# A change to a kernel

A Trainium2 kernel in raw Bass. Each change is traced through the code before it is run; then its result is given, and at the end why.

## The inputs

The reference program's inputs, by name, type and shape:

~~~text
x: float32 [8, 56, 128]
ctx_1024: float32 [8, 1500, 128]
L0_xattn_sa_ln_g: float32 [128]
L0_xattn_sa_ln_b: float32 [128]
L0_xattn_sa_in_w: float32 [384, 128]
L0_xattn_sa_in_b: float32 [384]
L0_xattn_sa_out_w: float32 [128, 128]
L0_xattn_sa_out_b: float32 [128]
L0_xattn_ca_q_ln_g: float32 [128]
L0_xattn_ca_q_ln_b: float32 [128]
L0_xattn_ca_kv_ln_g: float32 [128]
L0_xattn_ca_kv_ln_b: float32 [128]
L0_xattn_ca_in_w: float32 [384, 128]
L0_xattn_ca_in_b: float32 [384]
L0_xattn_ca_out_w: float32 [128, 128]
L0_xattn_ca_out_b: float32 [128]
L0_xattn_moe_ln_g: float32 [128]
L0_xattn_moe_ln_b: float32 [128]
L0_xattn_router_w: float32 [8, 128]
L0_xattn_router_b: float32 [8]
L0_xattn_e_fc1_w: float32 [8, 512, 128]
L0_xattn_e_fc1_b: float32 [8, 512]
L0_xattn_e_fc2_w: float32 [8, 128, 512]
L0_xattn_e_fc2_b: float32 [8, 128]
L1_xattn_Wq: float32 [128, 128]
L1_xattn_bq: float32 [128]
L1_xattn_Wk: float32 [128, 128]
L1_xattn_bk: float32 [128]
L1_xattn_Wv: float32 [128, 128]
L1_xattn_bv: float32 [128]
L1_xattn_Wo: float32 [128, 128]
L1_xattn_bo: float32 [128]
L1_xattn_ln_gamma: float32 [128]
L1_xattn_ln_beta: float32 [128]
~~~

## The kernel

This version passes the check below. Parts that the changes do not touch are left out, as marked.

~~~python
from contextlib import ExitStack
import numpy as np
import concourse.bass as bass
from concourse import mybir
ALU = mybir.AluOpType
ACT = mybir.ActivationFunctionType
AX = mybir.AxisListType
F32 = mybir.dt.float32
BF16 = mybir.dt.bfloat16
B, L, D, T = 8, 56, 128, 1500
H, DH = 16, 8
E, DFF = 8, 512
EPS = 1e-5
N = B * L
TT, TP = 4, 112
PAIRS = H // 2
PR = 2 * DH
K_PART = (0, 0, 0, 1, 1, 2)
Q_PART = (0, 1, 2, 0, 1, 0)
TERMS = len(K_PART)
SROWS = TERMS * PR
MROWS = 2
KROWS = SROWS + MROWS
PC = 2 * L
KC = 125
NCH = T // KC
STEPS = NCH
HSTEP = STEPS // 2
TPAD = KC * (NCH - 1) + 128
THIRD = T // 3
CPT = NCH // 3
VW = 9
VCOLS = 160
SCALE = float(DH) ** -0.5
TILES = PAIRS * 3
CPE = DFF // D
FC1_AHEAD = 2
CHUNKS = E * CPE
HT, HN = TT // 2, N // 2
PTB = 4
WB = 3
N_LN = 5
RB0, TRI0 = 3 * D, 3 * D + E
K_STEP, V_STEP, BACK_STEP, FORTH_STEP, CTX_STEP = 0, 4, 7, 11, STEPS - 3
Q2_STEP, Q1_STEP = 1, 10
START_TILES = 18
def spread_tiles(own, per):
    tiles = [(0, j) for j in range(TILES - own, TILES)] + [(1, j) for j in range(TILES)]
    assert sum(per) == len(tiles)
    return [tiles[sum(per[:k]):sum(per[:k + 1])] for k in range(STEPS)]
STEP_TILES = spread_tiles(0, (3, 3, 3, 2, 2, 2, 2, 2, 1, 1, 2, 1))
OWN_MX_STEP, NEXT_MX_STEP = 1, 6
FIRST_TILES = spread_tiles(TILES - START_TILES, (3, 3, 3, 3, 2, 2, 3, 3, 2, 2, 2, 2))
FIRST_OWN_MX_STEP, FIRST_NEXT_MX_STEP = 3, 8
OUT_AT, LN_AT, ROUTER_AT, GATES_AT, B2_AT = (5, 10), (6, 10), (6, 11), (7, 9), (7, 11)
LN5_AT, Q2_AT = (0, 10), (1, 10)
SPLIT2_AT = ((1, 11), (2, 0), (2, 1))
TERNARY_AT = ((4, 5), (4, 6), (4, 7), (4, 9), (4, 10), (4, 11), (5, 4), (5, 5), (5, 6), (5, 7), (5, 9))
TAIL_BACK, TAIL_FORTH, TAIL_OUT, TAIL_LN, TAIL_ROUTER, TAIL_GATES, TAIL_B2 = 1, 3, 5, 9, 11, 18, 20
TAIL_EXP, V0_PLACE = 15, 10
V0_LN, V0_Q, V0_MAX = 4, 6, 21
V0_TILES = {i: ((2 * (i - 13), 2 * (i - 13) + 1) if i < 19 else (i - 7,)) for i in range(13, CHUNKS - 1)}
SA_STEPS = B + 4
SA_PIECES = {1: (("t", 0, 0), ("t", 0, 1)), 2: (("t", 0, 2),), 3: (("k", 0, 0),), 4: (("k", 0, 1),),
             5: (("k", 0, 2),), 7: (("t", 1, 0),), 8: (("t", 1, 1),), 9: (("t", 1, 2),)}
class Unit:
    def __init__(self, s, it, c):
        self.s, self.it, self.c = s, it, c
        self.par = c % 2
        self.u = c if it is None else it * 2 + c
    def __add__(self, d):
        return Unit(self.s, self.it, self.c + d)
    def exists(self):
        return 0 <= self.c < B
    def later(self, d):
        g = B * self.s + self.c + d
        return Unit(g // B, None, g % B) if g < 2 * B else None
    def first(self):
        return self.s == 0 and self.c == 0
    def tiles(self, k):
        if not (self + 1).exists():
            return []
        return FIRST_TILES[k] if self.first() else STEP_TILES[k]
    def mx_steps(self):
        return (FIRST_OWN_MX_STEP, FIRST_NEXT_MX_STEP) if self.first() else (OWN_MX_STEP, NEXT_MX_STEP)
    def count(self, per, off):
        base = (B * self.s + self.c) * per + off
        return base if self.it is None else self.it * (2 * per) + base
    def pass_par_count(self, per, off):
        base = self.c // 2 * per + off
        return base if self.it is None else self.it * per + base
    def par_count(self, per, off):
        base = (B // 2 * self.s + self.c // 2) * per + off
        return base if self.it is None else self.it * per + base
def wait(eng, sem, value):
    if not isinstance(value, int) or value > 0:
        eng.wait_ge(sem, value)
def run_windows(s, window):
    for u in range(B):
        window(Unit(s, None, u))
OUT_PARTS = (range(TT), range(0, HT), range(HT, TT), range(0, HT), range(HT, HT + 1), range(HT + 1, TT))
OUT_LAYER = (0, 1, 1, 2, 2, 2)
OUT_MISC = (1, 3, 4)
def token_tiles(n):
    return range(TT) if n < 2 else range(HT * (n % 2), HT * (n % 2 + 1))
def build_kernel(nc, x_in, ctx_in, ctxT_in, watt_in, vec_in, rows_in, rwT_in, w1T_in, w2T_in, b2_in,
                 ident_in, mask_in, out):
    with ExitStack() as ctx:
        def sb(name, shape, dt=F32):
            return ctx.enter_context(nc.sbuf_tensor(name, shape, dt))
        def sem(name):
            return ctx.enter_context(nc.semaphore(name))
        ST = ctx.enter_context(nc.psum_tensor("ST", [128, 2, 2, 512], F32))
        SM = ctx.enter_context(nc.psum_tensor("SM", [128, 2, 512], F32))
        PO = ctx.enter_context(nc.psum_tensor("PO", [128, 512], F32))
        MI = ctx.enter_context(nc.psum_tensor("MI", [128, 512], F32))
        MX = [ST[0:MROWS * 4, k % 2, 0, 4 * PC:4 * PC + L].bitcast(BF16) for k in (NEXT_MX_STEP, OWN_MX_STEP)]
        MX_APART = MI[0:MROWS * 4, 0:L].bitcast(BF16)
        OT = ST[:, FORTH_STEP % 2, 1, 4 * PC:4 * PC + L]
# ... lines 120 to 155 left out
        PT = pts[:].rearrange("p (b c n) -> p b c n", b=PTB, c=2)
# ... lines 157 to 190 left out
        K_BANKS = (ST[:, 0, 0], ST[:, 0, 1], MI)
        def tile_bank(j, banks):
            if j % banks < banks - 2:
                return ST[0:PC, 1, j % banks, 0:THIRD]
            return SM[0:PC, j % 2, 0:THIRD]
        def bias_q(layer):
            return vec[:, WB * layer:WB * layer + 1]
        def bias_k(layer):
            return vec[:, WB * layer + 1:WB * layer + 2]
        def bias_v(layer):
            return vec[:, WB * layer + 2:WB * layer + 3]
        def ln_vec(n, which):
            at = 3 * WB + 2 * n + which
            return vec[:, at:at + 1]
        LN_SA, LN_CAQ, LN_CAKV, LN_MOE, LN_L1 = range(N_LN)
        X_LN = (LN_SA, LN_CAQ, LN_MOE, LN_MOE, LN_L1, LN_L1)
# ... lines 207 to 236 left out
        qst_ready, sm_full, sm_red, nmx_ready, m1_ready, mparts_ready, mx_full, mx_evac = (
            sem("qst_ready"), sem("sm_full"), sem("sm_red"), sem("nmx_ready"), sem("m1_ready"),
            sem("mparts_ready"), sem("mx_full"), sem("mx_evac"))
# ... lines 240 to 253 left out
        def _(sp):
# ... lines 255 to 258 left out
            def load_ctx(n):
                if n.it is not None or n.c >= 2:
                    sp.wait_ge(xt_full, (n + -2).count(3, 3))
                src = ctx_in[bass.ds(n.u, 1)].rearrange("a (p c) d -> (a p) c d", c=NCH)
                sp.dma_start(cx[n.par][:], src).then_inc(ld_ctx[n.par], 16)
            def load_xT(n):
                sp.wait_ge(vp_full, (n + -2).count(3, 3))
                src = ctxT_in[bass.ds(n.u, 1)].rearrange("a d t -> (a d) t")
                sp.dma_start(xT[n.par][:], src).then_inc(ld_xT[n.par], 16)
# ... lines 268 to 276 left out
            def load_expert(e):
                w1 = w1T_in[bass.ds(e, 1)].rearrange("a i f -> (a i) f")
                w2 = w2T_in[bass.ds(e, 1)].rearrange("a f c d -> (a f) c d")
                sp.dma_start(w1s[e], w1).then_inc(ld_exp[e], 16)
                sp.dma_start(w2s[e], w2).then_inc(ld_exp[e], 16)
            def load_qall(n):
                cols = slice(0, N) if n == 0 else slice(HN * (n - 1), HN * n)
                for part, ready in enumerate((q1_ready, q2_ready, q3_ready)):
                    sp.wait_ge(ready, n + 1)
                    for t in range(TERMS):
                        if Q_PART[t] == part:
                            sp.dma_start(qall[t:SROWS:TERMS, :, cols], qsplit[:, part, cols]
                                         ).then_inc(qall_loaded, 16)
# ... lines 290 to 294 left out
            def restack(n, half):
                split = n.count(3, 3)
                if n.s or n.it is not None or n.c >= 2:
                    sp.wait_ge(st_full, (n + -2).count(STEPS, HSTEP * (half + 1)))
                sp.wait_ge(k3_done, split)
                for t in range(TERMS):
                    sp.dma_start(kst[n.par][t:SROWS:TERMS, 4 * half:4 * half + 4, 0:T],
                                 ksplit[n.par][64 * half:64 * half + 64, K_PART[t], :]
                                 ).then_inc(kst_loaded[half][n.par], 16)
            def place(n, half):
                if n.s == 0 and n.c == 1:
                    sp.wait_ge(qall_loaded, 16 * TERMS)
                if n.s == 1 and n.c in (1, B // 2):
                    sp.wait_ge(qall_loaded, 16 * TERMS * (2 + n.c // (B // 2)))
                if n.s or n.c >= 2:
                    sp.wait_ge(st_full, (n + -2).count(STEPS, HSTEP * (half + 1)))
                pairs = slice(4 * half, 4 * half + 4)
                for hh in range(2):
                    rows_of = slice(hh * DH * TERMS, (hh + 1) * DH * TERMS)
                    sp.dma_start(qst[n.par][rows_of, pairs, L * hh:L * (hh + 1)],
                                 qall[rows_of, pairs, L * n.c:L * (n.c + 1)]).then_inc(q_placed[half][n.par], 16)
# ... lines 316 to 347 left out
            restack(v0 + 1, 1)
            sp.wait_ge(pv_done, Unit(0, None, B - 1).count(STEPS, STEPS))
            for e in range(5, E):
                load_expert(e)
# ... lines 352 to 372 left out
            def spread_q(b):
                pool.wait_ge(sa_q, 1)
                wait(pool, sa_sm_full, b - 1)
                nc.gpsimd.tensor_tensor(
                    qbd[:, b % 2], q_sa[:, L * b:L * (b + 1)].unsqueeze(1).broadcast_to([128, H, L]),
                    mask[:, 0:H].unsqueeze(2).broadcast_to([128, H, L]), ALU.mult).then_inc(sa_qbd, 1)
            def token_rstd(n):
                pool.wait_ge(xvar_ready, n + 1)
                ts = token_tiles(n)
                t = slice(ts[0], ts[-1] + 1)
                nc.gpsimd.tensor_tensor(xrstd[:, t], xvar[:, t], half_neg[0:TP, t], ALU.pow).then_inc(xrstd_ready, 1)
            def ctx_rstd(n):
                pool.wait_ge(cvar_ready, n.count(1, 1))
                nc.gpsimd.tensor_tensor(crstd[n.par][:], cvar[n.par][:], half_neg[0:KC, 0:NCH], ALU.pow).then_inc(crstd_ready, 1)
            def ctx_normalise(n, thirds=range(3)):
                pool.wait_ge(crstd_ready, n.count(1, 1))
                for i in thirds:
                    for c in range(CPT * i, CPT * (i + 1)):
                        last = nc.gpsimd.tensor_scalar(cx[n.par][:, c], cx[n.par][:, c], cmv[n.par][:, c, 0:1],
                                                       crstd[n.par][:, c:c + 1], ALU.subtract, ALU.mult)
                    last.then_inc(cn_ready, 1)
            def k_rest(n, i):
                wait(pool, k3_done, n.count(3, i - 2))
                pool.wait_ge(k_evac, n.count(6, 2 * i + 2))
                c = slice(THIRD * i, THIRD * (i + 1))
                nc.gpsimd.tensor_tensor(kr[:, c], kf[:, c], ksplit[n.par][:, 0, c], ALU.subtract).then_inc(kr_done, 1)
            def k_third_part(n, i):
                pool.wait_ge(k2_done, n.count(3, i + 1))
                c = slice(THIRD * i, THIRD * (i + 1))
                nc.gpsimd.tensor_tensor(ksplit[n.par][:, 2, c], kr[:, c], ksplit[n.par][:, 1, c],
                                        ALU.subtract).then_inc(k3_done, 1)
            def gates_exp(h):
                pool.wait_ge(gexp_in, h + 1)
                t = slice(HT * h, HT * (h + 1))
                nc.gpsimd.tensor_tensor(gates[:, t], euler[:, t], lg[:, t], ALU.pow).then_inc(gexp_done, 1)
            def k_parts(n, ln_unit, between=None):
                k_rest(n, 0)
                k_rest(n, 1)
                if between is not None:
                    between()
                k_third_part(n, 0)
                k_rest(n, 2)
                k_third_part(n, 1)
                k_third_part(n, 2)
                if ln_unit is not None:
                    ctx_rstd(ln_unit)
# ... lines 419 to 467 left out
        def _(act):
            def evac_sa_v():
                for i in range(2):
                    act.wait_ge(sa_vp_full, i + 1)
                    if i == 0:
                        act.wait_ge(v_ones, 1)
                    dst = vaug_sa[:, 4 * i:4 * i + 4, 0:H * VW].rearrange("k b (h c) -> k b h c", c=VW)[:, :, :, 0:DH]
                    nc.scalar.activation(dst, ST[0:L, 0, i].rearrange("k (b h c) -> k b h c", b=4, c=DH),
                                         ACT.Copy).then_inc(sa_v_evac, 1)
            def evac_xT(n, thirds=range(3)):
                for i in thirds:
                    act.wait_ge(xt_full, n.count(3, i + 1))
                    if i == 0 and (n.it is not None or n.c >= 2):
                        act.wait_ge(vp_full, (n + -2).count(3, 3))
                    nc.scalar.activation(xT[n.par][:, THIRD * i:THIRD * (i + 1)], MI[:, 0:THIRD], ACT.Identity,
                                         bias=ln_vec(LN_CAKV, 1), scale=ln_vec(LN_CAKV, 0)).then_inc(xt_evac, 1)
            def evac_k(n, i, bank=MI):
                act.wait_ge(kp_full, n.count(3, i + 1))
                if i == 0:
                    for half in range(2):
                        wait(act, kst_loaded[half][n.par], n.par_count(16 * TERMS, 0))
                wait(act, kr_done, n.count(3, i - 2))
                c = slice(THIRD * i, THIRD * (i + 1))
                nc.scalar.activation(kf[:, c], bank[:, 0:THIRD], ACT.Identity, bias=bias_k(n.s + 1)).then_inc(k_evac, 1)
                nc.scalar.activation(ksplit[n.par][:, 0, c], bank[:, 0:THIRD], ACT.Identity,
                                     bias=bias_k(n.s + 1)).then_inc(k_evac, 1)
            def evac_v(n, i):
                act.wait_ge(vp_full, n.count(3, i + 1))
                if i == 0:
                    if n.s == 0 and n.c < 2:
                        act.wait_ge(v_ones, 2)
                    else:
                        act.wait_ge(pv_done, (n + -2).count(STEPS, STEPS))
                dst = vaug[n.par][:, CPT * i:CPT * (i + 1), 0:H * VW].rearrange(
                    "k b (h c) -> k b h c", c=VW)[:, :, :, 0:DH]
                nc.scalar.activation(dst, MI[0:KC, :].rearrange("k (b h c) -> k b h c", b=CPT, c=DH),
                                     ACT.Copy).then_inc(v_evac, 1)
            def evac_mx(n, half):
                act.wait_ge(mx_full, n.count(2, half + 1))
                prev = n + -1
                if n.s or n.it is not None or n.c >= 1:
                    act.wait_ge(shift_loaded[half][prev.par], prev.par_count(16, 16))
                bank = MX_APART if n.s == 1 and n.c == 0 and half == 0 else MX[half]
                nc.scalar.activation(mrow[:, half, :], bank, ACT.Copy
                                     ).then_inc(mx_evac, 1)
            def shift(n, half):
                act.wait_ge(mx_evac, n.count(2, half + 1))
                act.dma_start(qst[n.par][SROWS:KROWS, 4 * half:4 * half + 4, 0:PC], mrow[:, half, :]
                              ).then_inc(shift_loaded[half][n.par], 16)
            def exp_step(n, k):
                act.wait_ge(st_full, n.count(STEPS, k + 1))
                wait(act, pv_done, n.count(STEPS, k + 1 - PTB))
                nc.scalar.activation(PT[:, k % PTB], ST[:, k % 2, :, 0:4 * PC], ACT.Exp, scale=SCALE
                                     ).then_inc(exp_done, 1)
            def evac_po(n):
                act.wait_ge(pv_done, n.count(STEPS, STEPS))
                nc.scalar.activation(po[:], PO[:, 0:2 * PC], ACT.Copy).then_inc(po_evac, 1)
            def evac_on(n, bank=OT):
                act.wait_ge(ld_vec, 16)
                act.wait_ge(ont_full, n.count(1, 1))
                nc.scalar.activation(attnT[:, bass.ds(n.u * L, L)], bank, ACT.Identity,
                                     bias=bias_v(n.s + 1)).then_inc(ont_evac, 1)
# ... lines 530 to 551 left out
            def start_pass():
                first = Unit(0, None, 0)
                for i in range(3):
                    evac_v(first, i)
                evac_xT(first + 2, (0, 1))
                evac_mx(first, 0)
                shift(first, 0)
                evac_xT(first + 2, (2,))
# ... lines 560 to 566 left out
            def evac_piece(kind, unit, third):
                n = Unit(0, None, unit)
                if kind == "t":
                    evac_xT(n, (third,))
                else:
                    evac_k(n, third)
# ... lines 573 to 601 left out
            def gelu(h, i):
                g = CHUNKS * h + i
                act.wait_ge(fc1_full, g + 1)
                wait(act, fc2_step, g + 1 - CPE)
                nc.scalar.activation(h1[:, i % CPE], ST[:, 0, i % 2, 0:HN], ACT.Gelu,
                                     bias=vec[:, B1_AT + i:B1_AT + i + 1]).then_inc(gelu_done, 1)
# ... lines 608 to 624 left out
        def _(dve):
# ... lines 626 to 643 left out
            def token_normalise(n):
                dve.wait_ge(xrstd_ready, n + 1)
                for t in token_tiles(n):
                    last = nc.vector.tensor_scalar(xn[:, t], xt[:, t], xmv[:, t, 0:1], xrstd[:, t:t + 1],
                                                   ALU.subtract, ALU.mult)
                last.then_inc(xn_ready, 1)
            def token_gain(n):
                dve.wait_ge(lnt_full, n + 1)
                if n == 0:
                    dve.wait_ge(ld_vec, 16)
                cols = slice(TP * token_tiles(n)[0], TP * (token_tiles(n)[-1] + 1))
                src = SM[:, 0, 0:N] if n < 2 else MI[:, 0:HN]
                nc.vector.tensor_scalar(hT[:, cols], src, ln_vec(X_LN[n], 0), ln_vec(X_LN[n], 1),
                                        ALU.mult, ALU.add).then_inc(hT_ready, 1)
            def split_q(n, parts=range(3)):
                c = slice(0, N) if n == 0 else slice(HN * (n - 1), HN * n)
                src, layer = (SM[:, 0, 0:N], 1) if n == 0 else (MI[:, 0:HN], 2)
                if 0 in parts:
                    dve.wait_ge(qp_full, n + 1)
# ... lines 663 to 676 left out
            def ctx_stats(n, chunks):
                if chunks[0] == 0:
                    dve.wait_ge(ld_ctx[n.par], n.par_count(16, 16))
                for c in chunks:
                    last = nc.vector.bn_stats(cstat[:, c], cx[n.par][:, c])
                if chunks[-1] == NCH - 1:
                    last.then_inc(cstat_ready, 1)
            def ctx_aggregate(n):
                for c in range(NCH):
                    last = nc.vector.bn_aggr(cmv[n.par][:, c], cstat[:, c])
                last.then_inc(cmv_ready, 1)
                dve.wait_ge(cmv_ready, n.count(1, 1))
                nc.vector.tensor_scalar(cvar[n.par][:], cmv[n.par][:, :, 1], EPS, None, ALU.add).then_inc(cvar_ready, 1)
            def ctx_normalise(n, thirds=range(3)):
                dve.wait_ge(crstd_ready, n.count(1, 1))
                for i in thirds:
                    for c in range(CPT * i, CPT * (i + 1)):
                        last = nc.vector.tensor_scalar(cx[n.par][:, c], cx[n.par][:, c], cmv[n.par][:, c, 0:1],
                                                       crstd[n.par][:, c:c + 1], ALU.subtract, ALU.mult)
                    last.then_inc(cn_ready, 1)
            def k_second_part(n, i):
                dve.wait_ge(kr_done, n.count(3, i + 1))
                c = slice(THIRD * i, THIRD * (i + 1))
                nc.vector.tensor_copy(ksplit[n.par][:, 1, c], kr[:, c]).then_inc(k2_done, 1)
            def reduce_tile(n, j, banks=2):
                dve.wait_ge(sm_full, n.count(TILES, j + 1))
                nc.vector.tensor_reduce(mxp[:, j // 3, j % 3:j % 3 + 1], tile_bank(j, banks), AX.X,
                                        ALU.max).then_inc(sm_red, 1)
            def max_parts(n, half):
                dve.wait_ge(sm_red, n.count(TILES, TILES // 2 * (half + 1)))
                nc.vector.tensor_reduce(nmx[:], mxp[:, 4 * half:4 * half + 4], AX.X, ALU.max, negate=True
                                        ).then_inc(nmx_ready, 1)
                wait(dve, mx_full, n.count(2, half))
                dve.wait_ge(nmx_ready, n.count(2, half + 1))
                nc.vector.tensor_copy(mparts[:, 0], nmx[:]).then_inc(m1_ready, 1)
                dve.wait_ge(m1_ready, n.count(2, half + 1))
                nc.vector.tensor_tensor(mparts[:, 1], nmx[:], mparts[:, 0], ALU.subtract).then_inc(mparts_ready, 1)
            def place_q(n, half):
                if half == 0:
                    dve.wait_ge(qall_loaded, 16 * TERMS * (n.s + 1))
                    dve.wait_ge(ld_member, 32)
                if n.s:
                    dve.wait_ge(st_full, (n + -2).count(STEPS, HSTEP * (half + 1)))
                pairs = slice(4 * half, 4 * half + 4)
                for hh in range(2):
                    last = nc.vector.tensor_scalar(
                        qst[n.par][0:SROWS, pairs, L * hh:L * (hh + 1)], qall[:, pairs, bass.ds(n.u * L, L)],
                        member[:, hh:hh + 1], None, ALU.mult)
                last.then_inc(qst_ready, 1)
            def normalise(back, full, rden_sem, done, full_at, rden_at, par):
                dve.wait_ge(full, full_at)
                heads = back[0:L, 0:H * VW].rearrange("q (h x) -> q h x", x=VW)
                nc.vector.reciprocal(rden[:], heads[:, :, DH]).then_inc(rden_sem, 1)
                dve.wait_ge(rden_sem, rden_at)
                nc.vector.tensor_tensor(on[:, par], heads[:, :, 0:DH],
                                        rden[:].unsqueeze(2).broadcast_to([L, H, DH]), ALU.mult).then_inc(done, 1)
            def normalise_unit(n):
                normalise(MI, pot_full, rden_ready, norm_done, n.count(1, 1), n.count(1, 1), n.par)
            def add_projection(n):
                dve.wait_ge(op_full, n + 1)
                ts = OUT_PARTS[n]
                t = slice(ts[0], ts[-1] + 1)
                bank = MI if n in OUT_MISC else PO
                nc.vector.tensor_tensor(xt[:, t], xt[:, t],
                                        bank[0:TP, 0:D * len(ts)].rearrange("p (t d) -> p t d", d=D),
                                        ALU.add).then_inc(x_added, 1)
            def router_ranks(h):
# ... lines 744 to 755 left out
                nc.vector.tensor_tensor(cmp[:, 1, t], other, mine, ALU.is_equal)
                nc.vector.tensor_reduce(top[:, 0, t], lg[:, t], AX.X, ALU.max).then_inc(cmp_ready, 1)
                dve.wait_ge(cmp_ready, 3 * h + 1)
                eq = cmp[:, 1, t].rearrange("p t e f -> p t (e f)")
# ... lines 760 to 769 left out
            def router_gates(h):
                t = slice(HT * h, HT * (h + 1))
                dve.wait_ge(gexp_done, h + 1)
                dve.wait_ge(rank_ready, h + 1)
                nc.vector.tensor_tensor(gates[:, t], gates[:, t], rank[:, t], ALU.mult).then_inc(gate_step, 1)
                dve.wait_ge(gate_step, 3 * h + 1)
                nc.vector.tensor_reduce(top[:, 1, t], gates[:, t], AX.X, ALU.add).then_inc(gate_step, 1)
                dve.wait_ge(gate_step, 3 * h + 2)
                nc.vector.reciprocal(top[:, 2, t], top[:, 1, t]).then_inc(gate_step, 1)
                dve.wait_ge(gate_step, 3 * h + 3)
                nc.vector.tensor_tensor(gates[:, t], gates[:, t], top[:, 2, t].unsqueeze(2).broadcast_to([TP, HT, E]),
                                        ALU.mult).then_inc(gates_ready, 1)
            def copy_gates(h):
                dve.wait_ge(gt_full, h + 1)
                nc.vector.tensor_copy(gT[:, HN * h:HN * (h + 1)], MI[0:E, 0:HN]).then_inc(gT_ready, 1)
            def add_b2(h):
                t = slice(HT * h, HT * (h + 1))
                dve.wait_ge(b2_full, h + 1)
                nc.vector.tensor_tensor(xt[:, t], xt[:, t], MI[0:TP, 0:HT * D].rearrange("p (t d) -> p t d", d=D),
                                        ALU.add).then_inc(b2_added, 1)
            def add_expert(h, e):
                dve.wait_ge(fc2_step, CHUNKS * h + CPE * (e + 1))
                if e == 0:
                    dve.wait_ge(gates_ready, h + 1)
                    dve.wait_ge(b2_added, h + 1)
                wait(dve, expert_added, E * h + e)
                for t in range(HT):
                    tile = HT * h + t
                    last = nc.vector.scalar_tensor_tensor(
                        out=xt[:, tile], in0=ST[0:TP, 1, e % 2, D * t:D * (t + 1)], scalar=gates[:, tile, e:e + 1],
                        in1=xt[:, tile], op0=ALU.mult, op1=ALU.add)
                last.then_inc(expert_added, 1)
            def ternary_weights(m):
                if m == 0:
                    dve.wait_ge(gam_ready, 1)
                    nc.vector.tensor_scalar(thr[:, 0], gam[:], EPS, 0.5, ALU.add, ALU.mult)
                    nc.vector.tensor_scalar(thr[:, 1], gam[:], EPS, -0.5, ALU.add, ALU.mult).then_inc(thr_ready, 1)
                if 1 <= m <= 4:
                    w = m - 1
                    dve.wait_ge(thr_ready, 1)
                    nc.vector.tensor_scalar(wt[:, 0, w], watt[:, 2, w], thr[:, 0, w:w + 1], None, ALU.is_gt)
                    nc.vector.tensor_scalar(wt[:, 1, w], watt[:, 2, w], thr[:, 1, w:w + 1], None, ALU.is_lt
                                            ).then_inc(tern1, 1)
                if m == 5:
                    dve.wait_ge(tern1, 4)
                    nc.vector.tensor_tensor(wt[:, 0], wt[:, 0], wt[:, 1], ALU.subtract).then_inc(tern2, 1)
                if 6 <= m <= 9:
                    w = m - 6
                    dve.wait_ge(tern2, 1)
                    nc.vector.scalar_tensor_tensor(out=wt[:, 1, w], in0=wt[:, 0, w], scalar=gam[:, w:w + 1],
                                                   in1=watt[:, 2, w], op0=ALU.mult, op1=ALU.subtract).then_inc(tern3, 1)
                if m == 10:
                    dve.wait_ge(tern3, 4)
                    nc.vector.tensor_tensor(watt[:, 2], watt[:, 2], wt[:, 1], ALU.add).then_inc(wq_ready, 1)
            def window(n):
                nxt, k_unit = n + 1, n.later(2)
                ln_unit = n + 4 if n.s == 0 and (n + 4).exists() else None
                if not nxt.exists():
                    max_parts(n, 1)
                for k in range(STEPS):
                    tiles = n.tiles(k)
                    if tiles:
                        reduce_tile(n + tiles[0][0], tiles[0][1])
                        if k == 0 and not n.first():
                            max_parts(n, 1)
                    if k == BACK_STEP + 1 and (n + -1).exists():
                        normalise_unit(n + -1)
                    if nxt.exists():
                        for ahead, j in tiles[1:]:
                            reduce_tile(n + ahead, j)
                            if not ahead and j == TILES - 1:
                                max_parts(n, 1)
                        if (1, TILES // 2 - 1) in tiles:
                            max_parts(nxt, 0)
                    if 0 <= k - K_STEP - 1 < 3 and k_unit is not None:
                        k_second_part(k_unit, k - K_STEP - 1)
                    if n.s == 0 and (n.c, k) in TERNARY_AT:
                        ternary_weights(TERNARY_AT.index((n.c, k)))
                    if n.s == 0 and (n.c, k) == OUT_AT:
                        add_projection(1)
                    if n.s == 0 and (n.c, k) == (5, 11):
                        token_stats(2)
                    if n.s == 0 and (n.c, k) == (6, 9):
                        token_normalise(2)
                    if n.s == 0 and (n.c, k) == LN_AT:
                        token_gain(2)
                    if n.s == 0 and (n.c, k) == (7, 0):
                        router_ranks(0)
                    if n.s == 0 and (n.c, k) == (7, 5):
                        router_gates(0)
                    if n.s == 0 and (n.c, k) == GATES_AT:
                        copy_gates(0)
                    if n.s == 1 and (n.c, k) == (0, 4):
                        token_stats(5)
                    if n.s == 1 and (n.c, k) == (0, 9):
                        token_normalise(5)
                    if n.s == 1 and (n.c, k) == (0, 11):
                        token_gain(5)
                    if n.s == 1 and (n.c, k) in SPLIT2_AT:
                        split_q(2, (SPLIT2_AT.index((n.c, k)),))
                    if n.s == 1 and (n.c, k) == (7, 5):
                        add_projection(3)
                    if n.s == 1 and (n.c, k) == (7, 11):
                        add_projection(4)
                    if ln_unit is not None:
                        if k in (5, 6, 7, 8):
                            ctx_stats(ln_unit, range(3 * (k - 5), 3 * (k - 4)))
# ... lines 877 to 896 left out
            for i in range(SA_STEPS):
                if i < B:
                    dve.wait_ge(sa_sm_full, i + 1)
                    wait(dve, sa_sub, i)
                    scores = SM[0:PC, 0, 0:N].rearrange("q (p k) -> q p k", p=PAIRS)
                    nc.vector.tensor_reduce(nmx_sa[:], scores, AX.X, ALU.max, negate=True).then_inc(sa_max, 1)
                    dve.wait_ge(sa_max, i + 1)
                    wait(dve, sa_tp_full, i - 1)
# ... lines 905 to 935 left out
            ctx_aggregate(u0 + 3)
            first = u0
            place_q(first, 0)
            for j in range(START_TILES):
                reduce_tile(first, j, banks=4)
                if j == 3:
                    place_q(first, 1)
                if j in (1, 4, 7):
                    k_second_part(first + 1, j // 3)
                if j == TILES // 2 - 1:
                    max_parts(first, 0)
            run_windows(0, window)
            add_b2(0)
            v0 = Unit(1, None, 0)
            for i in range(CHUNKS):
                if i == TAIL_BACK:
                    normalise_unit(Unit(0, None, B - 1))
                if i == TAIL_OUT:
                    add_projection(2)
# ... lines 955 to 970 left out
            for i in range(CHUNKS):
# ... lines 972 to 978 left out
                for j in V0_TILES.get(i, ()):
                    reduce_tile(v0, j)
                    if j == TILES // 2 - 1:
                        max_parts(v0, 0)
                if i % CPE == CPE - 1:
                    add_expert(1, i // CPE)
            run_windows(1, window)
            normalise_unit(Unit(1, None, B - 1))
            add_projection(5)
        @block.tensor
        def _(pe):
            mm = nc.tensor.matmul
            def misc_free(prev):
                if prev is not None:
                    pe.wait_ge(*prev)
            def transpose_tokens(n, prev=None):
                misc_free(prev)
                pe.wait_ge(xn_ready, n + 1)
                for i, t in enumerate(token_tiles(n)):
                    bank = SM[:, 0] if n < 2 else MI
                    last = nc.tensor.transpose(bank[:, TP * i:TP * (i + 1)], xn[:, t], ident[0:TP, 0:TP])
                last.then_inc(lnt_full, 1)
                return hT_ready, n + 1
            def project_q(n, ln, prev=None):
                misc_free(prev)
                pe.wait_ge(hT_ready, ln + 1)
                if n == 0:
                    mm(SM[:, 0, 0:N], watt[:, 1, 0], hT[:], start=True, stop=True).then_inc(qp_full, 1)
                else:
                    mm(MI[:, 0:HN], watt[:, 2, 0], hT[:, HN * (n - 1):HN * n], start=True, stop=True
                       ).then_inc(qp_full, 1)
                return qf_ready, n + 1
            def project_out(n, done, prev=None):
                misc_free(prev)
                layer = OUT_LAYER[n]
                bank = MI if n in OUT_MISC else PO
                for i, t in enumerate(OUT_PARTS[n]):
                    tile = bank[0:TP, D * i:D * (i + 1)]
                    mm(tile, ones_row[:], rows[0:1, D * layer:D * (layer + 1)], start=True, stop=False)
                    if i == 0:
                        pe.wait_ge(*done)
                    last = mm(tile, attnT[:, TP * t:TP * (t + 1)], watt[:, layer, 3], start=False, stop=True)
                last.then_inc(op_full, 1)
                return x_added, n + 1
            def router(h, prev):
                misc_free(prev)
                pe.wait_ge(hT_ready, 3 + h)
                for t in range(HT):
                    at = HN * h + TP * t
                    last = mm(MI[0:TP, E * t:E * (t + 1)], hT[:, at:at + TP], rwT[:], start=True, stop=True)
                last.then_inc(rt_full, 1)
                return lg_ready, h + 1
            def transpose_gates(h, prev):
                misc_free(prev)
                pe.wait_ge(gates_ready, h + 1)
                for t in range(HT):
                    last = nc.tensor.transpose(MI[0:E, TP * t:TP * (t + 1)], gates[:, HT * h + t], ident[0:TP, 0:TP])
                last.then_inc(gt_full, 1)
                return gT_ready, h + 1
            def project_b2(h, prev):
                misc_free(prev)
                for t in range(HT):
                    at = HN * h + TP * t
                    last = mm(MI[0:TP, D * t:D * (t + 1)], gT[:, at:at + TP], b2[:], start=True, stop=True)
                last.then_inc(b2_full, 1)
                return b2_added, h + 1
            def transpose_ctx(n, i, prev):
                misc_free(prev)
                pe.wait_ge(cn_ready, n.count(3, i + 1))
                for c in range(CPT):
                    last = nc.tensor.transpose(MI[:, KC * c:KC * (c + 1)], cx[n.par][:, CPT * i + c],
                                               ident[0:KC, 0:KC])
                last.then_inc(xt_full, 1)
                return xt_evac, n.count(3, i + 1)
            def project_k(n, i, prev, bank=MI):
                misc_free(prev)
                if n.s == 0:
                    pe.wait_ge(xt_evac, n.count(3, i + 1))
                else:
                    pe.wait_ge(ld_xT[n.par], n.pass_par_count(16, 16))
                mm(bank[:, 0:THIRD], watt[:, n.s + 1, 1], xT[n.par][:, THIRD * i:THIRD * (i + 1)],
                   start=True, stop=True).then_inc(kp_full, 1)
                return k_evac, n.count(6, 2 * i + 2)
            def project_v(n, i, prev):
                misc_free(prev)
                if i == 0 and n.s == 0:
                    pe.wait_ge(xt_evac, n.count(3, 3))
                for c in range(CPT):
                    at = KC * (CPT * i + c)
                    last = mm(MI[0:KC, D * c:D * (c + 1)], xT[n.par][:, at:at + KC], watt[:, n.s + 1, 2],
                              start=True, stop=True)
                last.then_inc(vp_full, 1)
                return v_evac, n.count(3, i + 1)
            def project_k_apart(n, prev):
                for i in range(3):
                    last = project_k(n, i, prev, K_BANKS[i])
                return last
            def transpose_max(n, half):
                if n.first() and half == 0:
                    pe.wait_ge(identb_ready, 1)
                pe.wait_ge(mparts_ready, n.count(2, half + 1))
                bank = MX_APART if n.s == 1 and n.c == 0 and half == 0 else MX[half]
                nc.tensor.transpose(bank, mparts[:].rearrange("q m p -> q (m p)"),
                                    identb[0:PC, 0:PC]).then_inc(mx_full, 1)
            def transpose_po(back):
                rows_of = ident[:].rearrange("k (p x) -> k p x", x=32)
                for half in range(2):
                    for hh in range(2):
                        at = 4 * VW * (2 * half + hh)
                        last = mm(back[0:L, at:at + 4 * VW], po[:, PC * half + L * hh:PC * half + L * (hh + 1)],
                                  rows_of[:, :, VW * hh:VW * (hh + 1)], start=True, stop=True,
                                  skip_group_check=True)
                return last
            def output_back(n, prev):
                misc_free(prev)
                pe.wait_ge(po_evac, n.count(1, 1))
                transpose_po(MI).then_inc(pot_full, 1)
                return norm_done, n.count(1, 1)
            def output_forth(n, bank=OT):
                pe.wait_ge(norm_done, n.count(1, 1))
                mm(bank, on[:, n.par].rearrange("q h d -> q (h d)"), ident[0:L, 0:L], start=True, stop=True
                   ).then_inc(ont_full, 1)
            def scores(n, k):
                half = k // HSTEP
                if k % HSTEP == 0:
                    pe.wait_ge(shift_loaded[half][n.par], n.par_count(16, 16))
                wait(pe, exp_done, n.count(STEPS, k - 1))
                for cc in range(2):
                    at = KC * (2 * (k % HSTEP) + cc)
                    for p in range(4):
                        last = mm(ST[:, k % 2, cc, PC * p:PC * (p + 1)], kst[n.par][:, 4 * half + p, at:at + 128],
                                  qst[n.par][:, 4 * half + p], start=True, stop=True)
                last.then_inc(st_full, 1)
                own_mx, next_mx = n.mx_steps()
                if k == own_mx:
                    transpose_max(n, 1)
                if k == next_mx and (n + 1).exists():
                    transpose_max(n + 1, 0)
                if k == FORTH_STEP and (n + -1).exists():
                    output_forth(n + -1)
            def q_here(n, half):
                if n.c == 0:
                    pe.wait_ge(qst_ready, 2 * n.s + half + 1)
                else:
                    pe.wait_ge(q_placed[half][n.par], 32 * (n.s * (3 + n.par) + n.c // 2 + n.par))
            def max_tile(n, j, banks=2):
                if j == 0:
                    q_here(n, 0)
                    pe.wait_ge(kst_loaded[0][n.par], n.par_count(16 * TERMS, 16 * TERMS))
                if j == TILES // 2:
                    q_here(n, 1)
                    pe.wait_ge(kst_loaded[1][n.par], n.par_count(16 * TERMS, 16 * TERMS))
                wait(pe, sm_red, n.count(TILES, j + 1 - banks))
                at = THIRD * (j % 3)
                mm(tile_bank(j, banks), qst[n.par][0:SROWS, j // 3], kst[n.par][0:SROWS, j // 3, at:at + THIRD],
                   start=True, stop=True).then_inc(sm_full, 1)
            def values(n, k):
                half = k // HSTEP
                pe.wait_ge(exp_done, n.count(STEPS, k + 1))
                if k == 0:
                    wait(pe, po_evac, n.count(1, 0))
                if k < HSTEP:
                    pe.wait_ge(v_evac, n.count(3, (2 * k + 1) // CPT + 1))
                for cc in range(2):
                    c = 2 * (k % HSTEP) + cc
                    for p in range(4):
                        at = 2 * VW * (4 * half + p)
                        last = mm(PO[32 * p:32 * p + 32, PC * half:PC * (half + 1)], vaug[n.par][:, c, at:at + 32],
                                  PT[0:KC, k % PTB, cc, PC * p:PC * (p + 1)], start=(k == 0 and cc == 0),
                                  stop=(k % HSTEP == HSTEP - 1 and cc == 1), skip_group_check=True)
                last.then_inc(pv_done, 1)
            def window(n, prev):
                nxt, k_unit, prv = n.later(1), n.later(2), n + -1
                ln_unit = n + 3 if n.s == 0 and (n + 3).exists() else None
                for k in range(STEPS):
                    scores(n, k)
                    tiles = [(n + ahead, j) for ahead, j in n.tiles(k)]
                    if k % 2 == 0 and (k or prv.exists()):
                        of = n if k else prv
                        values(of, (k - 2) % STEPS)
                        values(of, (k - 1) % STEPS)
                    if tiles:
                        max_tile(*tiles[0])
                    for tile in tiles[1:-1]:
                        max_tile(*tile)
                    if 0 <= k - K_STEP < 3 and k_unit is not None:
                        if k_unit.s == 1 and k_unit.c == 0 and k == K_STEP:
                            pe.wait_ge(wq_ready, 1)
                        prev = project_k(k_unit, k - K_STEP, prev)
                    if k == BACK_STEP and prv.exists():
                        prev = output_back(prv, prev)
                    if 0 <= k - V_STEP < 3 and nxt is not None:
                        prev = project_v(nxt, k - V_STEP, prev)
                    if 0 <= k - CTX_STEP < 3 and ln_unit is not None:
                        prev = transpose_ctx(ln_unit, k - CTX_STEP, prev)
                    if n.s == 0 and (n.c, k) == OUT_AT:
                        prev = project_out(1, (ont_evac, B // 2), prev)
                    if n.s == 0 and (n.c, k) == LN_AT:
                        prev = transpose_tokens(2, prev)
                    if n.s == 0 and (n.c, k) == ROUTER_AT:
                        prev = router(0, prev)
                    if n.s == 0 and (n.c, k) == GATES_AT:
                        prev = transpose_gates(0, prev)
                    if n.s == 0 and (n.c, k) == B2_AT:
                        prev = project_b2(0, prev)
                    if n.s == 1 and (n.c, k) == LN5_AT:
                        prev = transpose_tokens(5, prev)
                    if n.s == 1 and (n.c, k) == Q2_AT:
                        prev = project_q(2, 5, prev)
                    if n.s == 1 and (n.c, k) == (7, 3):
                        prev = project_out(3, (ont_evac, B + B // 2), prev)
                    if n.s == 1 and (n.c, k) == (7, 10):
                        prev = project_out(4, (ont_evac, B + B - 2), prev)
                    if len(tiles) > 1:
                        max_tile(*tiles[-1])
                return prev
            def run_pass(s, prev):
                for c in range(B):
                    prev = window(Unit(s, None, c), prev)
                return prev
            u0, u1 = Unit(0, None, 0), Unit(0, None, 1)
            pe.wait_ge(ld_x, 32)
            transpose_tokens(0)
            pe.wait_ge(ld_w, 16)
            pe.wait_ge(hT_ready, 1)
            mm(MI[:, 0:N], watt[:, 0, 0], hT[:], start=True, stop=True).then_inc(sa_qp_full, 1)
            mm(PO[:, 0:N], watt[:, 0, 1], hT[:], start=True, stop=True).then_inc(sa_kp_full, 1)
            for i in range(2):
                for c in range(4):
                    b = 4 * i + c
                    last = mm(ST[0:L, 0, i, D * c:D * (c + 1)], hT[:, L * b:L * (b + 1)], watt[:, 0, 2],
                              start=True, stop=True)
                last.then_inc(sa_vp_full, 1)
            pe.wait_ge(sa_q, 1)
            pe.wait_ge(wabs_ready, 1)
            pe.wait_ge(padded, 1)
            mm(MI[:, 0:4], mean_w[:], wabs[:], start=True, stop=True).then_inc(gam_full, 1)
            prev = (gam_ready, 1)
            def piece(kind, unit, third, prev):
                n = Unit(0, None, unit)
                if kind == "t":
                    return transpose_ctx(n, third, prev)
                return project_k(n, third, prev)
            for i in range(SA_STEPS):
                pieces = SA_PIECES.get(i, ())
# ... lines 1224 to 1254 left out
                if 0 <= i - 2 < B:
# ... lines 1256 to 1266 left out
                    last.then_inc(sa_pv, 1)
                if len(pieces) > 1:
                    prev = piece(*pieces[1], prev)
                if 0 <= i - 3 < B:
# ... lines 1271 to 1280 left out
            project_q(0, 1)
            for j in range(START_TILES):
                max_tile(u0, j, banks=4)
                if j in (1, 4, 7):
                    prev = project_v(u0, j // 3, prev)
                if j in (10, 13, 16):
                    prev = transpose_ctx(u0 + 2, (10, 13, 16).index(j), prev)
                if j == TILES // 2 + 3:
                    transpose_max(u0, 0)
            prev = run_pass(0, prev)
            last, v0 = Unit(0, None, B - 1), Unit(1, None, 0)
            def fc1(h, i):
                g = CHUNKS * h + i
                if h == 0 and i % CPE == 0:
                    pe.wait_ge(ld_exp[i // CPE], 32)
                if g < FC1_AHEAD:
                    pe.wait_ge(exp_done, last.count(STEPS, STEPS - 1))
                else:
                    pe.wait_ge(gelu_done, g + 1 - FC1_AHEAD)
                if i == 0:
                    pe.wait_ge(hT_ready, 3 + h)
                mm(ST[:, 0, i % 2, 0:HN], w1s[i // CPE][:, D * (i % CPE):D * (i % CPE + 1)], hT[:, HN * h:HN * (h + 1)],
                   start=True, stop=True).then_inc(fc1_full, 1)
            def fc2(h, i):
                e, c = i // CPE, i % CPE
                pe.wait_ge(gelu_done, CHUNKS * h + i + 1)
                if c == 0:
                    wait(pe, expert_added, E * h + e - 1)
                for t in range(HT):
                    mm_of = mm(ST[0:TP, 1, e % 2, D * t:D * (t + 1)], h1[:, c, TP * t:TP * (t + 1)], w2s[e][:, c],
                               start=(c == 0 and t == 0), stop=(c == CPE - 1), skip_group_check=True)
                mm_of.then_inc(fc2_step, 1)
            for i in range(FC1_AHEAD):
                fc1(0, i)
            values(last, STEPS - 2)
            values(last, STEPS - 1)
            for i in range(CHUNKS):
                if i + FC1_AHEAD < CHUNKS:
# ... lines 1319 to 1337 left out
            for i in range(CHUNKS):
# ... lines 1339 to 1345 left out
                for j in V0_TILES.get(i, ()):
                    max_tile(v0, j)
                if i == V0_MAX:
                    misc_free(prev)
# ... lines 1350 to 1352 left out
            last = Unit(1, None, B - 1)
            values(last, STEPS - 2)
            values(last, STEPS - 1)
            prev = output_back(last, prev)
            output_forth(last)
            project_out(5, (ont_evac, 2 * B))
def _orders():
    n = np.arange(D)
    q_order = (n % PAIRS) * PR + n // PAIRS
    k_order = ((n // 64) * 4 + n % 4) * PR + n % 64 // 4
    half, member, pair, dim = n // 64, n // 32 % 2, n // 8 % 4, n % 8
    o_order = (8 * half + 2 * pair + member) * DH + dim
    return q_order, k_order, o_order
def kernel(**inputs):
# ... lines 1367 to 1371 left out
    def attention(wq, wk, wv, wo, k_order):
        return np.stack([wq.T[:, q_order], wk.T[:, k_order], wv.T, wo.T[o_order]])
# ... lines 1374 to 1385 left out
    before = np.tril(np.ones((E, E), np.float32), -1)
# ... lines 1387 to 1404 left out
    for name, array in arrays.items():
        feeds[f"in_{name}"] = np.ascontiguousarray(array)
        args.append(nc.dram_tensor(f"in_{name}", array.shape, F32, kind="ExternalInput").ap())
    args.append(nc.dram_tensor("out_x", (N, D), F32, kind="ExternalOutput").ap())
# ... lines 1409 to 1412 left out
~~~

## The check

Each version is built for the chip and then run in the instruction-level simulator with its race detector on. The run must end, and the outputs must be finite and agree with the reference within bounds. A version can fail by a data race, a semaphore race, a deadlock, NaN or inf, wrong values, a read of memory that it has not written, or a refusal by the build. The simulator fills memory that was never written with NaN and refuses most reads of bytes that still belong to an earlier tile.

## Change 1, to the kernel above

~~~diff
--- before.py
+++ after.py
@@ -44,14 +44,22 @@
 K_STEP, V_STEP, BACK_STEP, FORTH_STEP, CTX_STEP = 0, 4, 7, 11, STEPS - 3
 Q2_STEP, Q1_STEP = 1, 10
 START_TILES = 18
+STEP_TILES = (
+    ((1, 2, 2), (1, 0, 1), (1, 1, 1), (0, 1, 0), (0, 2, 0), (2, 0, 0),
+     (0, 2, 0), (2, 0, 0), (0, 0, 0), (0, 1, 0), (2, 0, 1), (0, 1, 0)),
+    ((1, 2, 2), (1, 0, 1), (1, 1, 0), (0, 0, 1), (1, 1, 0), (1, 1, 1),
+     (0, 1, 2), (0, 0, 0), (2, 0, 1), (1, 0, 0), (0, 0, 1), (0, 1, 0)))
+FIRST_TILES = tuple((0, c - 1, 1) for c in (3, 3, 3, 3, 2, 2, 3, 3, 2, 2, 2, 2))
 def spread_tiles(own, per):
     tiles = [(0, j) for j in range(TILES - own, TILES)] + [(1, j) for j in range(TILES)]
-    assert sum(per) == len(tiles)
-    return [tiles[sum(per[:k]):sum(per[:k + 1])] for k in range(STEPS)]
-STEP_TILES = spread_tiles(0, (3, 3, 3, 2, 2, 2, 2, 2, 1, 1, 2, 1))
-OWN_MX_STEP, NEXT_MX_STEP = 1, 6
-FIRST_TILES = spread_tiles(TILES - START_TILES, (3, 3, 3, 3, 2, 2, 3, 3, 2, 2, 2, 2))
-FIRST_OWN_MX_STEP, FIRST_NEXT_MX_STEP = 3, 8
+    assert sum(map(sum, per)) == len(tiles)
+    dealt = iter(tiles)
+    return [[[next(dealt) for _ in range(count)] for count in step] for step in per]
+STEP_TILES = [spread_tiles(0, per) for per in STEP_TILES]
+FIRST_TILES = spread_tiles(TILES - START_TILES, FIRST_TILES)
+OWN_MX_STEP, NEXT_MX_STEP = 2, 7
+FIRST_OWN_MX_STEP, FIRST_NEXT_MX_STEP = 4, 9
+VALUE_STEPS, LAST_VALUE_STEPS = (0, 4, 8), tuple(range(0, STEPS, 2))
 OUT_AT, LN_AT, ROUTER_AT, GATES_AT, B2_AT = (5, 10), (6, 10), (6, 11), (7, 9), (7, 11)
 LN5_AT, Q2_AT = (0, 10), (1, 10)
 SPLIT2_AT = ((1, 11), (2, 0), (2, 1))
@@ -79,8 +87,18 @@
         return self.s == 0 and self.c == 0
     def tiles(self, k):
         if not (self + 1).exists():
+            return [], [], []
+        return FIRST_TILES[k] if self.first() else STEP_TILES[self.s][k]
+    def value_steps(self):
+        return VALUE_STEPS if (self + 1).exists() else LAST_VALUE_STEPS
+    def values(self, k):
+        steps = self.value_steps()
+        if k not in steps:
             return []
-        return FIRST_TILES[k] if self.first() else STEP_TILES[k]
+        if k:
+            return [(self, past) for past in range(max(of for of in steps if of < k), k)]
+        prv = self + -1
+        return [(prv, past) for past in range(prv.value_steps()[-1], STEPS)] if prv.exists() else []
     def mx_steps(self):
         return (FIRST_OWN_MX_STEP, FIRST_NEXT_MX_STEP) if self.first() else (OWN_MX_STEP, NEXT_MX_STEP)
     def count(self, per, off):
@@ -827,13 +845,11 @@
                 if not nxt.exists():
                     max_parts(n, 1)
                 for k in range(STEPS):
-                    tiles = n.tiles(k)
+                    tiles = sum(n.tiles(k), [])
                     if tiles:
                         reduce_tile(n + tiles[0][0], tiles[0][1])
                         if k == 0 and not n.first():
                             max_parts(n, 1)
-                    if k == BACK_STEP + 1 and (n + -1).exists():
-                        normalise_unit(n + -1)
                     if nxt.exists():
                         for ahead, j in tiles[1:]:
                             reduce_tile(n + ahead, j)
@@ -841,6 +857,8 @@
                                 max_parts(n, 1)
                         if (1, TILES // 2 - 1) in tiles:
                             max_parts(nxt, 0)
+                    if k == BACK_STEP and (n + -1).exists():
+                        normalise_unit(n + -1)
                     if 0 <= k - K_STEP - 1 < 3 and k_unit is not None:
                         k_second_part(k_unit, k - K_STEP - 1)
                     if n.s == 0 and (n.c, k) in TERNARY_AT:
@@ -1152,15 +1170,13 @@
                 ln_unit = n + 3 if n.s == 0 and (n + 3).exists() else None
                 for k in range(STEPS):
                     scores(n, k)
-                    tiles = [(n + ahead, j) for ahead, j in n.tiles(k)]
-                    if k % 2 == 0 and (k or prv.exists()):
-                        of = n if k else prv
-                        values(of, (k - 2) % STEPS)
-                        values(of, (k - 1) % STEPS)
-                    if tiles:
-                        max_tile(*tiles[0])
-                    for tile in tiles[1:-1]:
-                        max_tile(*tile)
+                    front, middle, back = n.tiles(k)
+                    for ahead, j in front:
+                        max_tile(n + ahead, j)
+                    for of, past in n.values(k):
+                        values(of, past)
+                    for ahead, j in middle:
+                        max_tile(n + ahead, j)
                     if 0 <= k - K_STEP < 3 and k_unit is not None:
                         if k_unit.s == 1 and k_unit.c == 0 and k == K_STEP:
                             pe.wait_ge(wq_ready, 1)
@@ -1189,8 +1205,8 @@
                         prev = project_out(3, (ont_evac, B + B // 2), prev)
                     if n.s == 1 and (n.c, k) == (7, 10):
                         prev = project_out(4, (ont_evac, B + B - 2), prev)
-                    if len(tiles) > 1:
-                        max_tile(*tiles[-1])
+                    for ahead, j in back:
+                        max_tile(n + ahead, j)
                 return prev
             def run_pass(s, prev):
                 for c in range(B):
~~~

### Trace

1. Hunks in order.
 - Constants: `STEP_TILES` becomes one table per pass with (front, middle, back) counts. `FIRST_TILES` is dealt likewise. `OWN_MX_STEP, NEXT_MX_STEP` go from 1, 6 to 2, 7, and the first-window pair from 3, 8 to 4, 9. `VALUE_STEPS` and `LAST_VALUE_STEPS` are new. The MX constants also feed the unedited list `MX`, which names PSUM banks in `ST`.
 - `Unit`: `tiles` returns three lists; `value_steps` and `values` are new.
 - DVE `window`: tiles are flattened, and `normalise_unit` moves from step 8 to step 7, after the reduces.
 - PE `window`: front tiles, then batched values (PT slots, `pv_done`), then middle; back tiles stay last (`SM`, `sm_full`, `sm_red`).

2. Do the tables deal exactly? TILES = 8·3 = 24. Pass 0 per step: 5, 2, 3, 1, 2, 2, 2, 2, 0, 1, 3, 1 = 24. Pass 1: 5, 2, 2, 1, 2, 3, 3, 0, 3, 1, 1, 1 = 24. First: 3+3+3+3+2+2+3+3+2+2+2+2 = 30 = 6 own + 24 next. The assert `sum(map(sum, per)) == len(tiles)` holds for all three. Each triple holds three counts, so `front, middle, back = n.tiles(k)` unpacks; the last unit returns three empty lists.

3. Are the partial maxima ready before their transposes? Tile 11 of the next unit closes half 0. In pass 0 the running sum is 5, 7, 10, 11, 13, so it falls in step 4; pass 1 gives 5, 7, 9, 10, 12, also step 4. Both precede step 7. In the first window the next unit's tile 11 is the 18th item, and the sums 3, 6, 9, 12, 14, 16, 19 put it in step 6, before step 9. Own tile 23 is the sixth item, step 1, before step 4. For later units tile 23 was reduced in the previous window or is followed by `max_parts(n, 1)` at step 0, before step 2. This ordering holds.

4. Can batching values starve the PT ring of 4? `exp_step` waits `pv_done` for k+1-4, and `scores(n, k)` waits `exp_done` for k-1.
 - Step 0 issues the previous unit's values 8 to 11. Its exp 11 needs 8 values, issued by that unit's step 8.
 - Step 4: `scores(n, 4)` needs exps 0 to 2. Exp 2 needs the previous unit's values through 10, issued at step 0. Values 0 to 3 need exp 3, which needs all 12 previous values. Met.
 - Step 8: scores need exps through 6, and exp 6 needs 3 values, issued at step 4. Values 4 to 7 need exp 7, which needs 4 values. Met.
 - Last unit: `LAST_VALUE_STEPS` gives 0, 2, ..., 10, so at step 2 values 0, 1 go out and by step 10 values 8, 9. The tail issues 10 and 11. At its step 0 the previous unit's `value_steps()[-1]` is 8, giving 8 to 11.
 No cycle appears in the printed waits. The ACT window order is left out, so nothing is claimed about it.

5. Does moving `normalise_unit` deadlock? PE issues `output_back` at step 7 before the back tiles. DVE first reduces all the tiles of step 7, then waits `pot_full`. In pass 0 step 7 is (2, 0, 0), in pass 1 (0, 0, 0), so no back tile exists there. The first window has a back tile but no previous unit. The DVE operands are unchanged. That closes.

6. The moved MX constants reach `MX = [ST[0:MROWS * 4, k % 2, 0, 4 * PC:4 * PC + L].bitcast(BF16) for k in (NEXT_MX_STEP, OWN_MX_STEP)]`. Before, NEXT = 6 put `MX[0]` in `ST[:, 0, 0]` and OWN = 1 put `MX[1]` in `ST[:, 1, 0]`. Now NEXT = 7 puts `MX[0]` in `ST[:, 1, 0]`, and OWN = 2 puts `MX[1]` in `ST[:, 0, 0]`. The halves have swapped banks. PC = 112, so the columns are 448 to 503 on partitions 0 to 7. Within windows the parities agree: steps 2 and 4 even, 7 and 9 odd, so each transpose still follows the scores of its own bank, whose columns are 0 to 447. Does anything else use `ST[:, 1, 0]` outside windows?

7. The start loop does. It calls `max_tile(u0, j, banks=4)`, and `tile_bank` with `j % banks < banks - 2` returns `ST[0:PC, 1, j % banks, 0:THIRD]`. THIRD = 1500/3 = 500. So tiles 0, 4, 8, 12 and 16 write `ST[0:112, 1, 0, 0:500]`, which covers columns 448 to 499 of the new `MX[0]`.
 The loop runs 18 tiles, and `if j == TILES // 2 + 3: transpose_max(u0, 0)` fires at j = 15. For u0, s = 0, so the bank is `MX[0]`, not `MX_APART`.

8. Is tile 12 finished with when that transpose writes? `max_tile(u0, 15)` waits `sm_red` ≥ 15+1-4 = 12, so tiles 0 to 11 are reduced. `transpose_max` waits `mparts_ready` ≥ 1, and DVE raises that from `max_parts(first, 0)` at j == 11, before `reduce_tile(first, 12, banks=4)`. Nothing makes PE wait for reduce 12. The transpose thus writes columns 448 to 503 of the bank while DVE may still read tile 12 over columns 0 to 499 of partitions 0 to 111. These accesses overlap in bytes and are unordered.

9. Is the transposed max read before tile 16 overwrites it? After j = 15 PE runs `max_tile(u0, 16)`, whose wait is `sm_red` ≥ 13, a DVE reduce. It writes `ST[0:112, 1, 0, 0:500]`. ACT reads `MX[0]` in `evac_mx(first, 0)` after `mx_full` ≥ 1, raising `mx_evac`. PE never waits for `mx_evac` between the transpose and tile 16; in this loop `prev` is consulted only by the MI users, and the next such call, `transpose_ctx` at j = 16, comes after the tile. DVE's reduces 12 onward do not wait on ACT either. So the PE write and the ACT read of columns 448 to 499 are unordered. In the reverse outcome the half-0 shift row for u0 holds raw scores.
 The old `MX[0]` in `ST[:, 0, 0]` was out of reach of these tiles, since `tile_bank` uses only `ST[.., 1, ..]` and `SM`.

10. Can the PSUM hardware hide this? The Trainium skill's PSUM page says the hardware does not arbitrate two engines on one bank and quadrant, and that a semaphore must guard by bank; colliding reads return wrong data. Semaphores alone decide, and steps 8 and 9 find none.

11. Remaining place: v0's half-0 transpose at the second pass uses `MX_APART` in MI, untouched. The pass-1 start tiles use the default banks = 2, where `j % 2 < 0` never holds, so they stay in `SM`. The conflict is confined to the opening of pass 0, which every run executes.

12. Weighing: the tables, PT ring and normalise move hold up. The parity flip drops u0's half-0 maximum into a bank shared with start tiles 12 and 16, with no ordering against the DVE reduce or the ACT read. Wrong values are possible as a consequence, but the race detector should meet the unordered accesses first. The forecast is a data race in PSUM.

Verdict before the run: it fails with a data race (chance of passing: 4 in 100).

### Result

The version failed with a data race.

~~~text
PsumBankConflict: PSUM bank conflict (core 0): PE WRITE(ST) and the earlier DVE READ(ST) both use PSUM bank 2, partitions 0-31, and nothing orders them: the earlier instruction is DVE instruction #210 and engine PE is only synchronized with DVE instructions through #209.
Prior Instruction I-2672 : DVE TensorReduce wait:S[sm_full]>=13 out=[dt.float32@mxp_set+12:[[24, 112], [1, 1]]] in=[dt.float32@ST_set+1024:[[2048, 112], [1, 500]]] op=AluOpType.max axis=AxisListType.X  update:S[sm_red]++1
Current Instruction I-4602 :  PE Matmult wait:S[mparts_ready]>=1 out=[dt.bfloat16@ST_set+2944:[[4096, 8], [1, 112]]] in=[dt.bfloat16@identb_set:[[128, 112], [1, 112]], dt.bfloat16@mparts_set:[[8, 112], [1, 8]]] start_tensor_calc=True stop_tensor_calc=True is_transpose=True tile_size=(128, 32) tile_position=(0, 0)  update:S[mx_full]++1
~~~

## Trying a fix

Steps 6 to 8 found this: DVE #210, `sm_full` ≥ 13, is tile 12's reduce at `ST_set+1024`; PE's transpose at bfloat16 offset 2944 is column 448 there. Only #209 is covered. Unit 0's half 0 needs `ST[:, 0, 0]`, now `MX[1]`, on PE and ACT; this also cures step 9.

~~~diff
--- before.py
+++ after.py
@@ -526,5 +526,5 @@
                 if n.s or n.it is not None or n.c >= 1:
                     act.wait_ge(shift_loaded[half][prev.par], prev.par_count(16, 16))
-                bank = MX_APART if n.s == 1 and n.c == 0 and half == 0 else MX[half]
+                bank = MX_APART if n.s == 1 and n.c == 0 and half == 0 else MX[1 if n.first() else half]
                 nc.scalar.activation(mrow[:, half, :], bank, ACT.Copy
                                      ).then_inc(mx_evac, 1)
@@ -1096,5 +1096,5 @@
                     pe.wait_ge(identb_ready, 1)
                 pe.wait_ge(mparts_ready, n.count(2, half + 1))
-                bank = MX_APART if n.s == 1 and n.c == 0 and half == 0 else MX[half]
+                bank = MX_APART if n.s == 1 and n.c == 0 and half == 0 else MX[1 if n.first() else half]
                 nc.tensor.transpose(bank, mparts[:].rearrange("q m p -> q (m p)"),
                                     identb[0:PC, 0:PC]).then_inc(mx_full, 1)
~~~

Unit 0's first maximum returns to the bank it used before the change, which no start tile touches. `scores(u0, 0)` waits for `shift_loaded[0]`, so ACT's read is over before that bank is written, and half 1 follows at step 4. No semaphore count changes. The remaining risk is the left-out ACT window: it likely takes its steps from `mx_steps()`, but a fixed step or a wait tuned to the old value order would now show. Chance of passing: 80 in 100.

The patched version passed the check.

The run confirms that unit 0's first maximum is safe in `ST[:, 0, 0]` and that the moved steps, value batches and tile tables pass with it; it was not run on a chip. The patch cures the fault, adds no wait and gives up no part of the change. The forecast's remark on the ACT window was a guess at left-out lines. `MX[1]` suits unit 0 only while `OWN_MX_STEP` is even.

## Why change 1 failed

Two engines may not use one PSUM bank and quadrant unless something orders them. The rule comes from the message and from the Trainium skill's PSUM page. Before the change `NEXT_MX_STEP` was 6, an even step, so `MX[0]` lay outside every bank that `tile_bank` names, and no wait against the start tiles was needed. That page measures a TensorE write against a VectorE read as a hardware error with wrong reads, so a run on a chip could raise that error and reduce wrong values if the two meet.

The trace in hindsight. The trace reached the reported pair, and steps 6 to 8 decided it. The result settles the doubt about tile 12. Step 9's second fault, tile 16 overwriting `MX[0]` before `evac_mx` reads it, was not reported by itself; the patched version does not have it, since unit 0's first maximum no longer lies in a start tile's bank. Step 4 made no claim about the ACT window order, whose lines are left out. The patched version keeps the new steps and banks inside the windows and passes, which bears steps 4 and 11 out in the simulator.

To carry over. When a schedule constant changes, look for its other uses: where its parity also picks a PSUM bank, list everything that touches the new bank, the opening loop before the windows included, and check that every two accesses by different engines to one quadrant of it are ordered by semaphores, directly or through other waits.
